# A change to a kernel

A Trainium2 kernel in raw Bass. Each change is traced through the code before it is run; then its result is given, and at the end why.

## The kernel

This version passes the check below. Parts that the changes do not touch are left out, as marked.

~~~python
from contextlib import ExitStack
import concourse.bass as bass
from concourse import mybir
from concourse.alu_op_type import AluOpType as ALU
F32 = mybir.dt.float32
F32R = mybir.dt.float32r
BF16 = mybir.dt.bfloat16
U32 = mybir.dt.uint32
ACT = mybir.ActivationFunctionType
AX_X = mybir.AxisListType.X
P = 128
T = 256
C = 128
H = 16
D = C // H
HEAD_ROWS = 4 * D
HEADS_IN_TILE = 3
SHIFT = HEADS_IN_TILE * HEAD_ROWS
ROWS = SHIFT + 2
HALF = H // 2
TILES = 3
GROUP = 4
GROUPS = H // GROUP
VW = 2 * D
EPS = 1e-5
NEG = -1.0e37
DMA = 16
LEAD = 5
def join_stats(nc, dve, stats, joined, mean, var_eps, joined_1, joined_2, eps_done, n):
# ... lines 30 to 37 left out
    nc.vector.tensor_tensor(var_eps[:, :], joined[:, :, 3], joined[:, :, 4], ALU.add).then_inc(eps_done, 1)
def known(eng, count):
    if not isinstance(count, int):
        eng.lower_val(count)
    return count
def attention(nc, x, ctx_t, g_x, w, x1, scratch):
    B = x.shape[0]
    TC = ctx_t.shape[2]
    CK = ctx_t.shape[1]
    NCH = -(-TC // P)
    TAIL = TC - (NCH - 1) * P
    STEPS = NCH + 2
    BSTEPS = STEPS * GROUPS
    NFULL = TC // 512
    REST = TC - NFULL * 512
    REST_W = REST + REST % 2
    SCALE = float(D) ** -0.5
    assert BSTEPS % 2 == 0 and BSTEPS % 3 == 0 and GROUP * REST_W <= 512
    UNITS = [("cross", qt, i, kc) for qt in range(2) for i in range(GROUP) for kc in range(NFULL)]
    UNITS += [("cross_rest", qt, 0, 0) for qt in range(2)]
    UNITS += [("self_first", 0, 0, 0), ("self_second", 1, 0, 0), ("self_second", 1, 2, 0)]
    NU = len(UNITS)
    def units_at(pos):
        return range(NU * pos // STEPS, NU * (pos + 1) // STEPS)
    def target(j):
        s, pos = divmod(j + LEAD, STEPS)
        ahead, g = divmod(1 + s, GROUPS)
        return ahead, g, pos
    def in_half(g, i):
        h8 = GROUP * (g % 2) + i
        return g // 2, h8, h8 // HEADS_IN_TILE, h8 % HEADS_IN_TILE
    qs, kself_s, kx_s, ys = scratch["q"], scratch["kself"], scratch["kx"], scratch["y"]
    Wq, Wk, Wv, Wcq, Wp = w["Wq"], w["Wk"], w["Wv"], w["Wcq"], w["Wp"]
    with ExitStack() as ctx:
        def sb(name, shape, dt=F32):
            return ctx.enter_context(nc.sbuf_tensor(name, shape, dt))
        def psum(name, shape):
            return ctx.enter_context(nc.psum_tensor(name, shape, F32))
        def sem(name):
            return ctx.enter_context(nc.semaphore(name))
# ... lines 78 to 83 left out
        ident_b = sb("ident_b", [P, P], BF16)
        mask_q = sb("mask_q", [P, 2, T], BF16)
        mask_k = sb("mask_k", [P, 2, T], BF16)
        minus_half = sb("minus_half", [P, 2])
        kx = [sb(f"kx{i}", [ROWS, TILES, TC], F32R) for i in range(2)]
        kself = [sb(f"kself{i}", [ROWS, TILES, T], F32R) for i in range(2)]
        qx = [sb(f"qx{i}", [ROWS, HALF, T], F32R) for i in range(2)]
        qself = [sb(f"qself{i}", [ROWS, HALF, T], F32R) for i in range(2)]
        v_all = sb("v_all", [P, STEPS, C])
        v_half = [sb(f"v_half{i}", [P, STEPS, HALF, VW]) for i in range(2)]
# ... lines 94 to 101 left out
        max_s = sb("max_s", [P, GROUP, 2])
# ... lines 103 to 105 left out
        probs = sb("probs", [P, 3, GROUP * T])
# ... lines 107 to 109 left out
        y_sum = sb("y_sum", [P, T])
        att = sb("att", [P, 2, C])
        x_new = sb("x_new", [P, 2, C])
        ps_s = psum("ps_s", [P, 2, GROUP * T])
        ps_a = psum("ps_a", [P, 2, 512])
        ps_m = psum("ps_m", [P, 512])
        ps_y = psum("ps_y", [P, 2, T])
        consts_in = sem("consts_in")
        zeroed = sem("zeroed")
        ones_set = sem("ones_set")
        masks_zero = sem("masks_zero")
# ... lines 121 to 149 left out
        unit_reduced = sem("unit_reduced")
# ... lines 151 to 156 left out
        scores_ready = sem("scores_ready")
        exp_done = sem("exp_done")
# ... lines 159 to 170 left out
        HALF_DMAS = 3 + 2 + 2 * HEADS_IN_TILE
        NCK = -(-TC // 512)
        NCV = -(-NCH // 4)
        N_CONST = 12
        J_LN, J_XN, J_XT, J_QK, J_CQ, J_REC, J_OUT = 2, 3, 4, 6, 8, 4, 12
        J_CK = [14, 16, 18, 20][:NCK]
        J_CV = [22, 24, 27, 29][:NCV]
        J_V = 31
        J_SHIFT = [STEPS * g + 10 for g in range(GROUPS)]
        block = ctx.enter_context(nc.Block())
        @block.sync
        def _(sp):
            def load_x(c):
                sp.wait_ge(zeroed, 1)
                if not (isinstance(c, int) and c == 0):
                    sp.wait_ge(xn_done, c)
                sp.dma_start(x_in[:, :, :], x[c, :, :].rearrange("(t p) c -> p t c", p=P)).then_inc(x_loaded, DMA)
                sp.wait_ge(zeroed, 1)
                if not (isinstance(c, int) and c == 0):
                    sp.wait_ge(cv_ps, c * NCV)
                sp.dma_start(ctx_in[:, :], ctx_t[c, :, :]).then_inc(ctx_loaded, DMA)
            def store_q_parts(c):
                sp.wait_ge(zeroed, 1)
                sp.wait_ge(qk_lo, c + 1)
                for a in range(2):
                    for b in range(2):
                        sp.dma_start(qs[c, 0, :, a, b, :, :], parts[:, 0, a, :].bitcast(F32)).then_inc(qk_stored, DMA)
                        sp.dma_start(kself_s[c, :, a, b, :, :], parts[:, 1, b, :].bitcast(F32)).then_inc(qk_stored, DMA)
                sp.wait_ge(zeroed, 1)
                sp.wait_ge(cq_lo, c + 1)
                for a in range(2):
                    for b in range(2):
                        sp.dma_start(qs[c, 1, :, a, b, :, :], parts[:, 2, a, :].bitcast(F32)).then_inc(qk_stored, DMA)
            def store_k_parts(c):
                sp.wait_ge(zeroed, 1)
                sp.wait_ge(ck_lo, (c + 1) * NCK)
                for a in range(2):
                    for b in range(2):
                        sp.dma_start(kx_s[c, :, a, b, :, :], ck_parts[:, b, :].bitcast(F32)).then_inc(kx_stored, DMA)
            def load_half(c, half):
                q_rows, k_rows = known(sp, (c + 1) * 12 * DMA), known(sp, (c + 1) * 4 * DMA)
                read = known(sp, (c - 1) * BSTEPS + (half + 1) * (BSTEPS // 2))
                sp.wait_ge(zeroed, 1)
                sp.wait_ge(qk_stored, q_rows)
                sp.wait_ge(kx_stored, k_rows)
                if not (isinstance(c, int) and c == 0):
                    sp.wait_ge(scores_ready, read)
                h0 = half * HALF
                kxr = kx_s[c, h0:h0 + HALF].rearrange("h a b d n -> (h a b d) n")
                ksr = kself_s[c, h0:h0 + HALF].rearrange("h a b d n -> (h a b d) n")
                for g in range(TILES):
                    r0, r1 = g * SHIFT, min((g + 1) * SHIFT, HALF * HEAD_ROWS)
                    sp.dma_start(kx[half][0:r1 - r0, g, :].bitcast(F32), kxr[r0:r1, :]).then_inc(half_in[half], DMA)
                sp.dma_start(kself[half][0:SHIFT, 0:2, :].bitcast(F32),
                             ksr[0:2 * SHIFT, :].rearrange("(g r) n -> r g n", g=2)).then_inc(half_in[half], DMA)
                sp.dma_start(kself[half][0:HALF * HEAD_ROWS - 2 * SHIFT, 2, :].bitcast(F32),
                             ksr[2 * SHIFT:, :]).then_inc(half_in[half], DMA)
                for st, dst in enumerate((qself[half], qx[half])):
                    src = qs[c, st, h0:h0 + HALF].rearrange("h a b d n -> (a b d) h n")
                    for q in range(HEADS_IN_TILE):
                        sp.dma_start(dst[q * HEAD_ROWS:(q + 1) * HEAD_ROWS, q:HALF:HEADS_IN_TILE, :].bitcast(F32),
                                     src[:, q:HALF:HEADS_IN_TILE, :]).then_inc(half_in[half], DMA)
            def store_shift(s, g):
                sp.wait_ge(shift_t_done, s + 1)
# ... lines 235 to 240 left out
                                     shift_t[r:r + n, :].bitcast(F32)).then_inc(shift_in, DMA)
            def store_y(b, g):
                copied = known(sp, GROUPS * b + g + 1)
                sp.wait_ge(zeroed, 1)
                sp.wait_ge(y_copied, copied)
                for i in range(GROUP):
                    sp.dma_start(ys[b, :, GROUP * g + i, :, :].rearrange("s r q -> r s q"),
                                 y_raw[32 * i:32 * i + VW, g % 2, :, :]).then_inc(y_stored[g % 2], DMA)
            def load_y(b):
                stored = known(sp, (b + 1) * (GROUPS // 2) * GROUP * DMA)
                sp.wait_ge(zeroed, 1)
                for even_odd in y_stored:
                    sp.wait_ge(even_odd, stored)
                for st in range(2):
# ... lines 255 to 257 left out
                                     ).then_inc(y_loaded, DMA)
                sp.dma_start(x_res[:, :, :], x[b, :, :].rearrange("(t p) c -> p t c", p=P)).then_inc(xres_loaded, DMA)
            def store_x1(b):
                sp.wait_ge(zeroed, 1)
                sp.wait_ge(x1_done, b + 1)
                sp.dma_start(x1[b, :, :].rearrange("(t p) c -> p t c", p=P), x_new[:, :, :]).then_inc(x1_stored, DMA)
            def element(b, first, last):
                if not last:
                    load_x(b + 1)
                if not first:
                    load_half(b, 1)
                    store_y(b - 1, GROUPS - 1)
                    load_y(b - 1)
                if not last:
                    store_q_parts(b + 1)
                store_shift(GROUPS * b + 1, 1)
                if not first:
                    store_x1(b - 1)
                store_y(b, 0)
                if not last:
                    store_k_parts(b + 1)
                store_shift(GROUPS * b + 2, 2)
                store_y(b, 1)
                if not last:
                    load_half(b + 1, 0)
                store_shift(GROUPS * b + 3, 3)
                store_y(b, 2)
                if not last:
                    store_shift(GROUPS * b + 4, 0)
            for dst, src in ((wq_sb, Wq), (wk_sb, Wk), (wcq_sb, Wcq), (wv_sb, Wv), (wp_sb, Wp),
                             (wck_sb, w["Wck"]), (wcv_sb, w["Wcv"])):
                sp.dma_start(dst[:, :], src).then_inc(consts_in, DMA)
            sp.dma_start(bias_sb[:, :], w["qk_bias"]).then_inc(consts_in, DMA)
            for st, n in enumerate(("bcv", "bv")):
                sp.dma_start(v_bias[:, st, :], w[n].rearrange("(a n) -> a n", a=1).broadcast_to([P, C])).then_inc(consts_in, DMA)
            sp.dma_start(bp_row[:, :], w["bp"].rearrange("(a n) -> a n", a=1).broadcast_to([P, C])).then_inc(consts_in, DMA)
            sp.dma_start(gate_in[:, :], g_x.rearrange("(a n) -> a n", a=1).broadcast_to([P, 1])).then_inc(consts_in, DMA)
            load_x(0)
            store_q_parts(0)
            store_k_parts(0)
            sp.wait_ge(zeroed, 1)
            sp.wait_ge(ones_set, 1)
            load_half(0, 0)
            load_half(0, 1)
# ... lines 302 to 309 left out
            sp.wait_ge(x1_stored, B * DMA)
        @block.tensor
        def _(pe):
            def scores(b, j):
                g, t = divmod(j, STEPS)
                if not (isinstance(b, int) and BSTEPS * b + j < 2):
                    pe.wait_ge(exp_done, BSTEPS * b + j - 1)
                if t == 0:
                    pe.wait_ge(shift_in, (GROUPS * b + g + 1) * 4 * DMA)
                out = ps_s[:, j % 2, :]
                if t < NCH:
                    n = P if t < NCH - 1 else TAIL
                    for i in range(GROUP):
                        half, h8, tile, _ = in_half(g, i)
                        mm = pe.matmul(out[0:n, i * T:(i + 1) * T], kx[half][:, tile, t * P:t * P + n],
                                       qx[half][:, h8, :], start=True, stop=True)
                elif t == NCH:
                    for pair in range(2):
                        pe.matmul(out[:, pair * 512:(pair + 1) * 512], ident_b[:, :],
                                  mask_k[:, 0:1, :].broadcast_to([P, 2, T]), start=True, stop=False)
                        for i in (2 * pair, 2 * pair + 1):
                            half, h8, tile, _ = in_half(g, i)
                            mm = pe.matmul(out[:, i * T:(i + 1) * T], kself[half][:, tile, 0:P],
                                           qself[half][:, h8, :], start=False, stop=(i % 2 == 1))
                else:
                    pe.matmul(out[:, 0:GROUP * P], ident_b[:, :],
                              mask_k[:, 1:2, P:T].broadcast_to([P, GROUP, P]), start=True, stop=False)
                    for i in range(GROUP):
                        half, h8, tile, _ = in_half(g, i)
                        mm = pe.matmul(out[:, i * P:(i + 1) * P], kself[half][:, tile, P:T],
                                       qself[half][:, h8, P:T], start=False, stop=(i == GROUP - 1))
                mm.then_inc(scores_ready, 1)
            def unit(b, g, u):
                number = NU * (GROUPS * b + g) + u
                if not (isinstance(b, int) and number < 2):
                    pe.wait_ge(unit_reduced, number - 1)
                kind, qt, i0, kc = UNITS[u]
                out = ps_a[:, (g + u) % 2, :]
                q = slice(qt * P, (qt + 1) * P)
                if kind == "cross":
                    half, h8, tile, _ = in_half(g, i0)
                    mm = pe.matmul(out, qx[half][0:SHIFT, h8, q], kx[half][0:SHIFT, tile, kc * 512:(kc + 1) * 512],
                                   start=True, stop=True)
                elif kind == "cross_rest":
                    for i in range(GROUP):
                        half, h8, tile, _ = in_half(g, i)
                        mm = pe.matmul(out[:, i * REST_W:(i + 1) * REST_W], qx[half][0:SHIFT, h8, q],
                                       kx[half][0:SHIFT, tile, TC - REST_W:TC], start=True, stop=True)
                elif kind == "self_first":
                    pe.matmul(out, ident_b[:, :], mask_q[:, 0:1, 0:P].broadcast_to([P, GROUP, P]), start=True, stop=False)
                    for i in range(GROUP):
                        half, h8, tile, _ = in_half(g, i)
                        mm = pe.matmul(out[:, i * P:(i + 1) * P], qself[half][0:SHIFT, h8, q],
                                       kself[half][0:SHIFT, tile, 0:P], start=False, stop=(i == GROUP - 1))
                else:
                    pe.matmul(out, ident_b[:, :], mask_q[:, 1:2, :].broadcast_to([P, 2, T]), start=True, stop=False)
                    for i in (i0, i0 + 1):
                        half, h8, tile, _ = in_half(g, i)
                        mm = pe.matmul(out[:, (i - i0) * T:(i - i0 + 1) * T], qself[half][0:SHIFT, h8, q],
                                       kself[half][0:SHIFT, tile, :], start=False, stop=(i == i0 + 1))
                mm.then_inc(unit_ready, 1)
            def operands_here(b, g):
                if g % 2 == 0:
                    pe.wait_ge(half_in[g // 2], (b + 1) * HALF_DMAS * DMA)
            def pv(b, j):
                g, t = divmod(j, STEPS)
                pe.wait_ge(exp_done, BSTEPS * b + j + 1)
                if t == 0:
                    if not (isinstance(b, int) and GROUPS * b + g == 0):
                        pe.wait_ge(y_copied, GROUPS * b + g)
                    if g % 2 == 0:
                        pe.wait_ge(vhalf_done[g // 2], b + 1)
                for i in range(GROUP):
                    half, h8, _, _ = in_half(g, i)
                    if t < NCH:
                        n = P if t < NCH - 1 else TAIL
                        mm = pe.matmul(ps_y[32 * i:32 * i + VW, 0, :], v_half[half][0:n, t, h8, :],
                                       probs[0:n, j % 3, i * T:(i + 1) * T], start=(t == 0), stop=(t == NCH - 1))
                    elif t == NCH:
                        mm = pe.matmul(ps_y[32 * i:32 * i + VW, 1, :], v_half[half][:, t, h8, :],
                                       probs[:, j % 3, i * T:(i + 1) * T], start=True, stop=False)
                    else:
                        mm = pe.matmul(ps_y[32 * i:32 * i + VW, 1, P:T], v_half[half][:, t, h8, :],
                                       probs[:, j % 3, i * P:(i + 1) * P], start=False, stop=True)
                mm.then_inc(pv_done, 1)
            def shift_job(s):
                pe.wait_ge(shift_lo, s + 1)
                pe.transpose(ps_m[0:4 * GROUP * 2, 0:P], shift[:, :, :].rearrange("p a n -> p (a n)").bitcast(F32),
                             ident[:, :]).then_inc(shift_ps, 1)
            def xn_job(c):
                pe.wait_ge(xn_done, c + 1)
                if not (isinstance(c, int) and c == 0):
                    pe.wait_ge(shift_t_done, GROUPS * c - GROUPS + 1)
                for t in range(2):
                    mm = pe.transpose(ps_m[:, t * P:(t + 1) * P], xn[:, t, :], ident[:, :])
                mm.then_inc(xnt_ps, 1)
# ... lines 406 to 441 left out
                mm.then_inc(out_ps, 1)
            def element(b, first, last):
                for j in range(BSTEPS):
                    if j + 1 < BSTEPS:
                        scores(b, j + 1)
                    elif not last:
                        scores(b + 1, 0)
                    ahead, g, pos = target(j)
                    mine = [] if last and ahead else list(units_at(pos))
                    if mine and pos == 0:
                        operands_here(b + ahead, g)
                    for u in mine[:1]:
                        unit(b + ahead, g, u)
                    if not last:
                        if j == J_XT:
                            xn_job(b + 1)
# ... lines 458 to 488 left out
                        if k == 2 and last or k == 3:
                            pe.wait_ge(shift_t_done, GROUPS * b + k + 1)
                        shift_job(GROUPS * b + 1 + k)
                    for u in mine[1:]:
                        unit(b + ahead, g, u)
                    pv(b, j)
            pe.wait_ge(consts_in, N_CONST * DMA)
            pe.wait_ge(masks_set, 4)
            pe.wait_ge(zeroed, 1)
            pe.wait_ge(ones_set, 1)
            xn_job(0)
            qk_job(0)
            cq_job(0)
            for n in range(NCK):
                ck_job(0, n)
            for n in range(NCV):
                cv_job(0, n)
            v_job(0)
            operands_here(0, 0)
            for u in range(NU):
                unit(0, 0, u)
            pe.wait_ge(v_done, 1)
            shift_job(0)
            for pos in range(LEAD):
                for u in units_at(pos):
                    unit(0, 1, u)
            scores(0, 0)
            element(0, True, False)
            with pe.Fori(1, B - 1) as b:
                element(b, False, False)
# ... lines 519 to 522 left out
        def _(act):
            def exp(b, j):
                g, t = divmod(j, STEPS)
                act.wait_ge(scores_ready, BSTEPS * b + j + 1)
                if not (isinstance(b, int) and BSTEPS * b + j < 3):
                    act.wait_ge(pv_done, BSTEPS * b + j - 2)
                n = TAIL if t == NCH - 1 else P
                width = GROUP * P if t == NCH + 1 else GROUP * T
                act.activation(probs[0:n, j % 3, 0:width], ps_s[0:n, j % 2, 0:width], ACT.Exp,
                               scale=SCALE).then_inc(exp_done, 1)
            def copy_y(b, g):
                act.wait_ge(pv_done, BSTEPS * b + (g + 1) * STEPS)
                if not (isinstance(b, int) and GROUPS * b + g < 2):
                    act.wait_ge(y_stored[g % 2], (GROUPS // 2 * b + g // 2) * GROUP * DMA)
                act.activation(y_raw[:, g % 2, :, :], ps_y[:, :, :], ACT.Copy).then_inc(y_copied, 1)
# ... lines 538 to 542 left out
            def qk(c):
                act.wait_ge(qk_ps, c + 1)
                if not (isinstance(c, int) and c == 0):
                    act.wait_ge(qk_stored, c * 12 * DMA)
                for i in range(2):
                    a = act.activation(parts[:, i, 0, :], ps_m[:, i * T:(i + 1) * T], ACT.Identity, bias=bias_sb[:, i:i + 1])
                a.then_inc(qk_hi, 1)
            def cq(c):
                act.wait_ge(cq_ps, c + 1)
                act.activation(parts[:, 2, 0, :], ps_m[:, 0:T], ACT.Identity, bias=bias_sb[:, 2:3]).then_inc(cq_hi, 1)
# ... lines 553 to 575 left out
            def element(b, first, last):
                for j in range(BSTEPS):
                    if j + 1 < BSTEPS:
                        exp(b, j + 1)
                    elif not last:
                        exp(b + 1, 0)
                    if j % STEPS == STEPS - 1:
                        copy_y(b, j // STEPS)
                    if not last:
                        if j == J_XT:
                            xnt(b + 1)
                        if j == J_QK:
                            qk(b + 1)
                        if j == J_CQ:
                            cq(b + 1)
                        if j in J_CK:
                            ck(b + 1, J_CK.index(j))
                        if j in J_CV:
                            cv(b + 1, J_CV.index(j))
                    if j in J_SHIFT and not (last and j == J_SHIFT[-1]):
                        shift_rows(GROUPS * b + 1 + J_SHIFT.index(j))
            act.wait_ge(consts_in, N_CONST * DMA)
            act.activation(gate[:, :], gate_in[:, :], ACT.Tanh).then_inc(gate_set, 1)
            act.wait_ge(zeroed, 1)
            xnt(0)
            qk(0)
            cq(0)
            for n in range(NCK):
                ck(0, n)
            for n in range(NCV):
                cv(0, n)
            shift_rows(0)
            exp(0, 0)
# ... lines 609 to 613 left out
        def _(dve):
            def reduce_unit(b, g, u):
                dve.wait_ge(unit_ready, NU * (GROUPS * b + g) + u + 1)
                kind, qt, i0, kc = UNITS[u]
                src = ps_a[:, (g + u) % 2, :]
                if kind == "cross":
                    out = max_x[:, i0, qt, kc:kc + 1]
                elif kind == "cross_rest":
                    out, src = max_x[:, :, qt, NFULL], src[:, 0:GROUP * REST_W].rearrange("p (i n) -> p i n", n=REST_W)
                elif kind == "self_first":
                    out, src = max_s[:, :, 0], src.rearrange("p (i n) -> p i n", n=P)
                else:
                    out, src = max_s[:, i0:i0 + 2, 1], src.rearrange("p (i n) -> p i n", n=T)
                nc.vector.tensor_reduce(out, src, AX_X, ALU.max).then_inc(unit_reduced, 1)
            def shift_parts(b, g):
                s = GROUPS * b + g
                dve.wait_ge(unit_reduced, NU * (s + 1))
                if not (isinstance(s, int) and s == 0):
                    dve.wait_ge(shift_ps, s)
# ... lines 633 to 640 left out
                nc.vector.tensor_tensor(shift[:, 1, :], flat, shift[:, 0, :].bitcast(F32), ALU.subtract).then_inc(shift_lo, 1)
            def ln_stats(c):
                dve.wait_ge(x_loaded, (c + 1) * DMA)
                for t in range(2):
                    a = nc.vector.bn_stats(stats[:, t, :], x_in[:, t, :])
                a.then_inc(stats_done, 1)
                dve.wait_ge(stats_done, c + 1)
                join_stats(nc, dve, stats, joined, mean, var_eps, joined_1, joined_2, eps_done, c)
            def ln_apply(c):
                dve.wait_ge(rstd_done, c + 1)
                for t in range(2):
                    a = nc.vector.tensor_scalar(xn[:, t, :], x_in[:, t, :], mean[:, t:t + 1], rstd[:, t:t + 1],
                                                ALU.subtract, ALU.mult)
                a.then_inc(xn_done, 1)
            def lo_part(out_lo, hi, src, bias):
                return nc.vector.scalar_tensor_tensor(out_lo, src, bias, hi.bitcast(F32), ALU.add, ALU.subtract)
            def qk(c):
                dve.wait_ge(qk_hi, c + 1)
                for i in range(2):
                    a = lo_part(parts[:, i, 1, :], parts[:, i, 0, :], ps_m[:, i * T:(i + 1) * T], bias_sb[:, i:i + 1])
                a.then_inc(qk_lo, 1)
            def cq(c):
                dve.wait_ge(cq_hi, c + 1)
                lo_part(parts[:, 2, 1, :], parts[:, 2, 0, :], ps_m[:, 0:T], bias_sb[:, 2:3]).then_inc(cq_lo, 1)
# ... lines 665 to 714 left out
                            reciprocals(b - 1)
                        if j == J_OUT + 1:
                            residual(b - 1)
            nc.vector.memset(ps_y[:, :, :], 0.0)
            nc.vector.memset(v_all[:, :, :], 0.0)
            for i in range(2):
                nc.vector.memset(v_half[i][:, :, :, :], 1.0)
                nc.vector.memset(kx[i][:, :, :].bitcast(F32), 0.0)
                nc.vector.memset(kself[i][:, :, :].bitcast(F32), 0.0)
                nc.vector.memset(qx[i][:, :, :].bitcast(F32), 0.0)
                a = nc.vector.memset(qself[i][:, :, :].bitcast(F32), 0.0)
            a.then_inc(zeroed, 1)
            dve.wait_ge(zeroed, 1)
            for i in range(2):
                nc.vector.memset(kx[i][SHIFT:ROWS, :, :].bitcast(F32), 1.0)
                a = nc.vector.memset(kself[i][SHIFT:ROWS, :, :].bitcast(F32), 1.0)
            a.then_inc(ones_set, 1)
            ln_stats(0)
            ln_apply(0)
            dve.wait_ge(consts_in, N_CONST * DMA)
            qk(0)
            cq(0)
# ... lines 737 to 753 left out
        def _(pool):
            def fill_v_half(b, half):
                pool.wait_ge(cv_done, (b + 1) * NCV)
                pool.wait_ge(v_done, b + 1)
                if not (isinstance(b, int) and b == 0):
                    pool.wait_ge(pv_done, (b - 1) * BSTEPS + (half + 1) * (BSTEPS // 2))
                for st, (n0, n1) in enumerate(((0, NCH), (NCH, NCH + 2))):
                    src = v_all[:, n0:n1, half * HALF * D:(half + 1) * HALF * D].rearrange("p n (h d) -> p n h d", d=D)
                    bias = v_bias[:, st:st + 1, half * HALF * D:(half + 1) * HALF * D].rearrange("p n (h d) -> p n h d", d=D)
                    a = nc.gpsimd.tensor_tensor(v_half[half][:, n0:n1, :, 0:D], src,
                                                bias.broadcast_to([P, n1 - n0, HALF, D]), ALU.add)
                a.then_inc(vhalf_done[half], 1)
            def rstd_of(c):
                pool.wait_ge(eps_done, c + 1)
                nc.gpsimd.tensor_tensor(rstd[:, :], var_eps[:, :], minus_half[:, :], ALU.pow).then_inc(rstd_done, 1)
            def normalise(b):
                pool.wait_ge(rec_done, b + 1)
                nc.gpsimd.tensor_tensor(y_nrm[:, :, :], y_in[:, :, 0, :], y_rec[:, :, :], ALU.mult).then_inc(nrm_done, 1)
                pool.wait_ge(nrm_done, b + 1)
                if not (isinstance(b, int) and b == 0):
                    pool.wait_ge(out_ps, b)
                nc.gpsimd.tensor_tensor(y_sum[:, :], y_nrm[:, 0, :], y_nrm[:, 1, :], ALU.add).then_inc(ysum_done, 1)
            def element(b, first, last):
                if not first:
                    fill_v_half(b, 1)
                if not last:
                    rstd_of(b + 1)
                if not first:
                    normalise(b - 1)
                if not last:
                    fill_v_half(b + 1, 0)
            nc.gpsimd.memset(minus_half[:, :], -0.5).then_inc(masks_zero, 1)
            for m in (ident, ident_b):
                nc.gpsimd.memset(m[:, :], 0.0).then_inc(masks_zero, 1)
            for m in (mask_q, mask_k):
                nc.gpsimd.memset(m[:, :, :], 0.0).then_inc(masks_zero, 1)
            pool.wait_ge(masks_zero, 5)
            for m in (ident, ident_b):
                nc.gpsimd.affine_select(out=m[:, :], in_=m[:, :], compare_op=ALU.not_equal, fill=1.0, base=0,
                                        pattern=[[-1, P]], channel_multiplier=1).then_inc(masks_set, 1)
            nc.gpsimd.affine_select(out=mask_q[:, :, :], in_=mask_q[:, :, :], compare_op=ALU.is_ge, fill=NEG, base=0,
                                    pattern=[[P, 2], [-1, T]], channel_multiplier=1).then_inc(masks_set, 1)
            nc.gpsimd.affine_select(out=mask_k[:, :, :], in_=mask_k[:, :, :], compare_op=ALU.is_ge, fill=NEG, base=0,
                                    pattern=[[-P, 2], [1, T]], channel_multiplier=-1).then_inc(masks_set, 1)
            rstd_of(0)
            pool.wait_ge(zeroed, 1)
            pool.wait_ge(consts_in, N_CONST * DMA)
            fill_v_half(0, 0)
            fill_v_half(0, 1)
            element(0, True, False)
            with pool.Fori(1, B - 1) as b:
                element(b, False, False)
            element(B - 1, False, True)
            normalise(B - 1)
def experts(nc, x1, g_f, w, out):
    R = x1.shape[0]
    E, _, HID = w["w1"].shape
    TR = 512
    NT = R // TR
    SUB = TR // P
    M = HID // P
    NE = E + 1
    with ExitStack() as ctx:
        def sb(name, shape, dt=F32):
            return ctx.enter_context(nc.sbuf_tensor(name, shape, dt))
        def psum(name, shape):
            return ctx.enter_context(nc.psum_tensor(name, shape, F32))
        def sem(name):
            return ctx.enter_context(nc.semaphore(name))
# ... lines 823 to 874 left out
        N_W = 8
        block = ctx.enter_context(nc.Block())
        @block.sync
        def _(sp):
# ... lines 879 to 892 left out
            sp.dma_start(rw2_sb[:, :, :], w["rw2"].rearrange("(m p) e -> p m e", p=P)).then_inc(w_in, DMA)
            sp.dma_start(rb2_row[:, :], w["rb2"].rearrange("(a n) -> a n", a=1).broadcast_to([P, E])).then_inc(w_in, DMA)
            sp.dma_start(b2_sb[:, :], w["b2"]).then_inc(w_in, DMA)
            sp.dma_start(gate_in[:, :], g_f.rearrange("(a n) -> a n", a=1).broadcast_to([P, 1])).then_inc(w_in, DMA)
            with sp.Fori(0, NT // 2 - 1) as i:
                for slot in range(2):
# ... lines 899 to 921 left out
            def hidden_slot(slot, e):
                return (slot * NE + e) % 2
# ... lines 924 to 978 left out
        def _(act):
# ... lines 980 to 1001 left out
            def tile(r, slot, last):
                for e in range(NE):
                    silu(r, slot, e)
                    if e == 2:
                        act.wait_ge(diff_done, r + 1)
                        act.activation(half_tanh[:, :], diff[:, :], ACT.Tanh, scale=0.5).then_inc(tanh_done, 1)
                    if e == 3:
                        act.wait_ge(gates_ps, r + 1)
# ... lines 1010 to 1118 left out
        def _(pool):
            def rstd_of(r):
                pool.wait_ge(eps_done, r + 1)
                nc.gpsimd.tensor_tensor(rstd[:, :], var_eps[:, :], minus_half[:, :], ALU.pow).then_inc(rstd_done, 1)
            nc.gpsimd.memset(minus_half[:, :], -0.5)
            nc.gpsimd.memset(ident[:, :], 0.0).then_inc(ident_set, 1)
            pool.wait_ge(ident_set, 1)
            nc.gpsimd.affine_select(out=ident[:, :], in_=ident[:, :], compare_op=ALU.not_equal, fill=1.0, base=0,
                                    pattern=[[-1, P]], channel_multiplier=1).then_inc(ident_set, 1)
            with pool.Fori(0, NT) as r:
                rstd_of(r)
def build(nc, a, out):
    B, _, _ = a["x"].shape
    TC = a["ctx_t"].shape[2]
    scratch = {
        "q": nc.dram_tensor("q_rows", [B, 2, H, 2, 2, D, T], F32, kind="Internal").ap(),
        "kself": nc.dram_tensor("kself_rows", [B, H, 2, 2, D, T], F32, kind="Internal").ap(),
        "kx": nc.dram_tensor("kx_rows", [B, H, 2, 2, D, TC], F32, kind="Internal").ap(),
        "y": nc.dram_tensor("y_rows", [B, 2, H, VW, T], F32, kind="Internal").ap(),
    }
    x1 = nc.dram_tensor("x1", [B, T, C], F32, kind="Internal").ap()
# ... lines 1140 to 1143 left out
def kernel(**inputs):
# ... lines 1145 to 1157 left out
    for n, v in i.items():
        v = np.ascontiguousarray(v)
        arrays[f"in_{n}"] = v
        aps[n] = nc.dram_tensor(f"in_{n}", v.shape, _mybir.dt.from_np(v.dtype), kind="ExternalInput").ap()
    out = nc.dram_tensor("out", i["x"].shape, _mybir.dt.from_np(i["x"].dtype), kind="ExternalOutput").ap()
# ... lines 1163 to 1166 left out
~~~

## The check

Each version is built for the chip and then run in the instruction-level simulator with its race detector on. The run must end, and the outputs must be finite and agree with the reference within bounds. A version can fail by a data race, a semaphore race, a deadlock, NaN or inf, wrong values, a read of memory that it has not written, or a refusal by the build. The simulator fills memory that was never written with NaN and refuses most reads of bytes that still belong to an earlier tile.

## Change 1, to the kernel above

~~~diff
--- before.py
+++ after.py
@@ -52,11 +52,13 @@
     REST = TC - NFULL * 512
     REST_W = REST + REST % 2
     SCALE = float(D) ** -0.5
-    assert BSTEPS % 2 == 0 and BSTEPS % 3 == 0 and GROUP * REST_W <= 512
+    BANKS = 3
+    assert BSTEPS % BANKS == 0 and GROUP * REST_W <= 512
     UNITS = [("cross", qt, i, kc) for qt in range(2) for i in range(GROUP) for kc in range(NFULL)]
     UNITS += [("cross_rest", qt, 0, 0) for qt in range(2)]
-    UNITS += [("self_first", 0, 0, 0), ("self_second", 1, 0, 0), ("self_second", 1, 2, 0)]
+    UNITS += [("self", qt, i, 0) for qt in range(2) for i in (0, 2)]
     NU = len(UNITS)
+    assert NU % BANKS == 0
     def units_at(pos):
         return range(NU * pos // STEPS, NU * (pos + 1) // STEPS)
     def target(j):
@@ -110,8 +112,8 @@
         y_sum = sb("y_sum", [P, T])
         att = sb("att", [P, 2, C])
         x_new = sb("x_new", [P, 2, C])
-        ps_s = psum("ps_s", [P, 2, GROUP * T])
-        ps_a = psum("ps_a", [P, 2, 512])
+        ps_s = psum("ps_s", [P, BANKS, 2, T])
+        ps_a = psum("ps_a", [P, BANKS, 512])
         ps_m = psum("ps_m", [P, 512])
         ps_y = psum("ps_y", [P, 2, T])
         consts_in = sem("consts_in")
@@ -172,7 +174,7 @@
         NCK = -(-TC // 512)
         NCV = -(-NCH // 4)
         N_CONST = 12
-        J_LN, J_XN, J_XT, J_QK, J_CQ, J_REC, J_OUT = 2, 3, 4, 6, 8, 4, 12
+        J_LN, J_XN, J_XT, J_QK, J_CQ, J_REC, J_OUT = 2, 3, 4, 6, 8, 8, 12
         J_CK = [14, 16, 18, 20][:NCK]
         J_CV = [22, 24, 27, 29][:NCV]
         J_V = 31
@@ -181,36 +183,36 @@
         @block.sync
         def _(sp):
             def load_x(c):
-                sp.wait_ge(zeroed, 1)
+                sp.wait_ge(masks_zero, 1)
                 if not (isinstance(c, int) and c == 0):
                     sp.wait_ge(xn_done, c)
                 sp.dma_start(x_in[:, :, :], x[c, :, :].rearrange("(t p) c -> p t c", p=P)).then_inc(x_loaded, DMA)
-                sp.wait_ge(zeroed, 1)
+                sp.wait_ge(masks_zero, 1)
                 if not (isinstance(c, int) and c == 0):
                     sp.wait_ge(cv_ps, c * NCV)
                 sp.dma_start(ctx_in[:, :], ctx_t[c, :, :]).then_inc(ctx_loaded, DMA)
             def store_q_parts(c):
-                sp.wait_ge(zeroed, 1)
+                sp.wait_ge(masks_zero, 1)
                 sp.wait_ge(qk_lo, c + 1)
                 for a in range(2):
                     for b in range(2):
                         sp.dma_start(qs[c, 0, :, a, b, :, :], parts[:, 0, a, :].bitcast(F32)).then_inc(qk_stored, DMA)
                         sp.dma_start(kself_s[c, :, a, b, :, :], parts[:, 1, b, :].bitcast(F32)).then_inc(qk_stored, DMA)
-                sp.wait_ge(zeroed, 1)
+                sp.wait_ge(masks_zero, 1)
                 sp.wait_ge(cq_lo, c + 1)
                 for a in range(2):
                     for b in range(2):
                         sp.dma_start(qs[c, 1, :, a, b, :, :], parts[:, 2, a, :].bitcast(F32)).then_inc(qk_stored, DMA)
             def store_k_parts(c):
-                sp.wait_ge(zeroed, 1)
+                sp.wait_ge(masks_zero, 1)
                 sp.wait_ge(ck_lo, (c + 1) * NCK)
                 for a in range(2):
                     for b in range(2):
                         sp.dma_start(kx_s[c, :, a, b, :, :], ck_parts[:, b, :].bitcast(F32)).then_inc(kx_stored, DMA)
             def load_half(c, half):
                 q_rows, k_rows = known(sp, (c + 1) * 12 * DMA), known(sp, (c + 1) * 4 * DMA)
-                read = known(sp, (c - 1) * BSTEPS + (half + 1) * (BSTEPS // 2))
-                sp.wait_ge(zeroed, 1)
+                read = known(sp, 2 * (c - 1) * BSTEPS + (half + 1) * BSTEPS)
+                sp.wait_ge(masks_zero, 1)
                 sp.wait_ge(qk_stored, q_rows)
                 sp.wait_ge(kx_stored, k_rows)
                 if not (isinstance(c, int) and c == 0):
@@ -241,14 +243,14 @@
                                      shift_t[r:r + n, :].bitcast(F32)).then_inc(shift_in, DMA)
             def store_y(b, g):
                 copied = known(sp, GROUPS * b + g + 1)
-                sp.wait_ge(zeroed, 1)
+                sp.wait_ge(masks_zero, 1)
                 sp.wait_ge(y_copied, copied)
                 for i in range(GROUP):
                     sp.dma_start(ys[b, :, GROUP * g + i, :, :].rearrange("s r q -> r s q"),
                                  y_raw[32 * i:32 * i + VW, g % 2, :, :]).then_inc(y_stored[g % 2], DMA)
             def load_y(b):
                 stored = known(sp, (b + 1) * (GROUPS // 2) * GROUP * DMA)
-                sp.wait_ge(zeroed, 1)
+                sp.wait_ge(masks_zero, 1)
                 for even_odd in y_stored:
                     sp.wait_ge(even_odd, stored)
                 for st in range(2):
@@ -258,7 +260,7 @@
                                      ).then_inc(y_loaded, DMA)
                 sp.dma_start(x_res[:, :, :], x[b, :, :].rearrange("(t p) c -> p t c", p=P)).then_inc(xres_loaded, DMA)
             def store_x1(b):
-                sp.wait_ge(zeroed, 1)
+                sp.wait_ge(masks_zero, 1)
                 sp.wait_ge(x1_done, b + 1)
                 sp.dma_start(x1[b, :, :].rearrange("(t p) c -> p t c", p=P), x_new[:, :, :]).then_inc(x1_stored, DMA)
             def element(b, first, last):
@@ -284,6 +286,7 @@
                 store_y(b, 2)
                 if not last:
                     store_shift(GROUPS * b + 4, 0)
+            load_x(0)
             for dst, src in ((wq_sb, Wq), (wk_sb, Wk), (wcq_sb, Wcq), (wv_sb, Wv), (wp_sb, Wp),
                              (wck_sb, w["Wck"]), (wcv_sb, w["Wcv"])):
                 sp.dma_start(dst[:, :], src).then_inc(consts_in, DMA)
@@ -292,7 +295,6 @@
                 sp.dma_start(v_bias[:, st, :], w[n].rearrange("(a n) -> a n", a=1).broadcast_to([P, C])).then_inc(consts_in, DMA)
             sp.dma_start(bp_row[:, :], w["bp"].rearrange("(a n) -> a n", a=1).broadcast_to([P, C])).then_inc(consts_in, DMA)
             sp.dma_start(gate_in[:, :], g_x.rearrange("(a n) -> a n", a=1).broadcast_to([P, 1])).then_inc(consts_in, DMA)
-            load_x(0)
             store_q_parts(0)
             store_k_parts(0)
             sp.wait_ge(zeroed, 1)
@@ -310,41 +312,35 @@
             sp.wait_ge(x1_stored, B * DMA)
         @block.tensor
         def _(pe):
-            def scores(b, j):
+            def scores(b, j, pair):
                 g, t = divmod(j, STEPS)
-                if not (isinstance(b, int) and BSTEPS * b + j < 2):
-                    pe.wait_ge(exp_done, BSTEPS * b + j - 1)
-                if t == 0:
+                k = 2 * (BSTEPS * b + j) + pair
+                if not (isinstance(k, int) and k < BANKS):
+                    pe.wait_ge(exp_done, k - BANKS + 1)
+                if t == 0 and pair == 0:
                     pe.wait_ge(shift_in, (GROUPS * b + g + 1) * 4 * DMA)
-                out = ps_s[:, j % 2, :]
-                if t < NCH:
-                    n = P if t < NCH - 1 else TAIL
-                    for i in range(GROUP):
-                        half, h8, tile, _ = in_half(g, i)
-                        mm = pe.matmul(out[0:n, i * T:(i + 1) * T], kx[half][:, tile, t * P:t * P + n],
+                out = ps_s[:, (2 * j + pair) % BANKS, :, :]
+                own = t - NCH
+                if own >= 0:
+                    qs_ = slice(own * P, (own + 1) * P)
+                    pe.matmul(out[:, :, qs_], ident_b[:, :], mask_k[:, own:own + 1, qs_].broadcast_to([P, 2, P]),
+                              start=True, stop=False, skip_group_check=True)
+                for i in (2 * pair, 2 * pair + 1):
+                    half, h8, tile, _ = in_half(g, i)
+                    if own < 0:
+                        n = P if t < NCH - 1 else TAIL
+                        mm = pe.matmul(out[0:n, i % 2, :], kx[half][:, tile, t * P:t * P + n],
                                        qx[half][:, h8, :], start=True, stop=True)
-                elif t == NCH:
-                    for pair in range(2):
-                        pe.matmul(out[:, pair * 512:(pair + 1) * 512], ident_b[:, :],
-                                  mask_k[:, 0:1, :].broadcast_to([P, 2, T]), start=True, stop=False)
-                        for i in (2 * pair, 2 * pair + 1):
-                            half, h8, tile, _ = in_half(g, i)
-                            mm = pe.matmul(out[:, i * T:(i + 1) * T], kself[half][:, tile, 0:P],
-                                           qself[half][:, h8, :], start=False, stop=(i % 2 == 1))
-                else:
-                    pe.matmul(out[:, 0:GROUP * P], ident_b[:, :],
-                              mask_k[:, 1:2, P:T].broadcast_to([P, GROUP, P]), start=True, stop=False)
-                    for i in range(GROUP):
-                        half, h8, tile, _ = in_half(g, i)
-                        mm = pe.matmul(out[:, i * P:(i + 1) * P], kself[half][:, tile, P:T],
-                                       qself[half][:, h8, P:T], start=False, stop=(i == GROUP - 1))
+                    else:
+                        mm = pe.matmul(out[:, i % 2, :], kself[half][:, tile, own * P:(own + 1) * P],
+                                       qself[half][:, h8, :], start=False, stop=(i % 2 == 1), skip_group_check=True)
                 mm.then_inc(scores_ready, 1)
             def unit(b, g, u):
                 number = NU * (GROUPS * b + g) + u
-                if not (isinstance(b, int) and number < 2):
-                    pe.wait_ge(unit_reduced, number - 1)
+                if not (isinstance(number, int) and number < BANKS):
+                    pe.wait_ge(unit_reduced, number - BANKS + 1)
                 kind, qt, i0, kc = UNITS[u]
-                out = ps_a[:, (g + u) % 2, :]
+                out = ps_a[:, u % BANKS, :]
                 q = slice(qt * P, (qt + 1) * P)
                 if kind == "cross":
                     half, h8, tile, _ = in_half(g, i0)
@@ -355,25 +351,22 @@
                         half, h8, tile, _ = in_half(g, i)
                         mm = pe.matmul(out[:, i * REST_W:(i + 1) * REST_W], qx[half][0:SHIFT, h8, q],
                                        kx[half][0:SHIFT, tile, TC - REST_W:TC], start=True, stop=True)
-                elif kind == "self_first":
-                    pe.matmul(out, ident_b[:, :], mask_q[:, 0:1, 0:P].broadcast_to([P, GROUP, P]), start=True, stop=False)
-                    for i in range(GROUP):
-                        half, h8, tile, _ = in_half(g, i)
-                        mm = pe.matmul(out[:, i * P:(i + 1) * P], qself[half][0:SHIFT, h8, q],
-                                       kself[half][0:SHIFT, tile, 0:P], start=False, stop=(i == GROUP - 1))
                 else:
-                    pe.matmul(out, ident_b[:, :], mask_q[:, 1:2, :].broadcast_to([P, 2, T]), start=True, stop=False)
+                    out = out.rearrange("p (i n) -> p i n", n=T)
+                    pe.matmul(out[:, :, q], ident_b[:, :], mask_q[:, qt:qt + 1, q].broadcast_to([P, 2, P]),
+                              start=True, stop=False, skip_group_check=True)
                     for i in (i0, i0 + 1):
                         half, h8, tile, _ = in_half(g, i)
-                        mm = pe.matmul(out[:, (i - i0) * T:(i - i0 + 1) * T], qself[half][0:SHIFT, h8, q],
-                                       kself[half][0:SHIFT, tile, :], start=False, stop=(i == i0 + 1))
+                        mm = pe.matmul(out[:, i - i0, :], qself[half][0:SHIFT, h8, q],
+                                       kself[half][0:SHIFT, tile, :], start=False, stop=(i == i0 + 1),
+                                       skip_group_check=True)
                 mm.then_inc(unit_ready, 1)
             def operands_here(b, g):
                 if g % 2 == 0:
                     pe.wait_ge(half_in[g // 2], (b + 1) * HALF_DMAS * DMA)
             def pv(b, j):
                 g, t = divmod(j, STEPS)
-                pe.wait_ge(exp_done, BSTEPS * b + j + 1)
+                pe.wait_ge(exp_done, 2 * (BSTEPS * b + j) + 2)
                 if t == 0:
                     if not (isinstance(b, int) and GROUPS * b + g == 0):
                         pe.wait_ge(y_copied, GROUPS * b + g)
@@ -390,7 +383,7 @@
                                        probs[:, j % 3, i * T:(i + 1) * T], start=True, stop=False)
                     else:
                         mm = pe.matmul(ps_y[32 * i:32 * i + VW, 1, P:T], v_half[half][:, t, h8, :],
-                                       probs[:, j % 3, i * P:(i + 1) * P], start=False, stop=True)
+                                       probs[:, j % 3, i * T + P:(i + 1) * T], start=False, stop=True)
                 mm.then_inc(pv_done, 1)
             def shift_job(s):
                 pe.wait_ge(shift_lo, s + 1)
@@ -442,16 +435,17 @@
                 mm.then_inc(out_ps, 1)
             def element(b, first, last):
                 for j in range(BSTEPS):
-                    if j + 1 < BSTEPS:
-                        scores(b, j + 1)
-                    elif not last:
-                        scores(b + 1, 0)
                     ahead, g, pos = target(j)
                     mine = [] if last and ahead else list(units_at(pos))
-                    if mine and pos == 0:
-                        operands_here(b + ahead, g)
-                    for u in mine[:1]:
-                        unit(b + ahead, g, u)
+                    for pair in range(2):
+                        if j + 1 < BSTEPS:
+                            scores(b, j + 1, pair)
+                        elif not last:
+                            scores(b + 1, 0, pair)
+                        if mine and pos == 0 and pair == 0:
+                            operands_here(b + ahead, g)
+                        if mine:
+                            unit(b + ahead, g, mine[pair])
                     if not last:
                         if j == J_XT:
                             xn_job(b + 1)
@@ -489,13 +483,9 @@
                         if k == 2 and last or k == 3:
                             pe.wait_ge(shift_t_done, GROUPS * b + k + 1)
                         shift_job(GROUPS * b + 1 + k)
-                    for u in mine[1:]:
-                        unit(b + ahead, g, u)
                     pv(b, j)
             pe.wait_ge(consts_in, N_CONST * DMA)
             pe.wait_ge(masks_set, 4)
-            pe.wait_ge(zeroed, 1)
-            pe.wait_ge(ones_set, 1)
             xn_job(0)
             qk_job(0)
             cq_job(0)
@@ -504,6 +494,7 @@
             for n in range(NCV):
                 cv_job(0, n)
             v_job(0)
+            pe.wait_ge(ones_set, 1)
             operands_here(0, 0)
             for u in range(NU):
                 unit(0, 0, u)
@@ -512,7 +503,8 @@
             for pos in range(LEAD):
                 for u in units_at(pos):
                     unit(0, 1, u)
-            scores(0, 0)
+            scores(0, 0, 0)
+            scores(0, 0, 1)
             element(0, True, False)
             with pe.Fori(1, B - 1) as b:
                 element(b, False, False)
@@ -523,13 +515,15 @@
         def _(act):
             def exp(b, j):
                 g, t = divmod(j, STEPS)
-                act.wait_ge(scores_ready, BSTEPS * b + j + 1)
                 if not (isinstance(b, int) and BSTEPS * b + j < 3):
                     act.wait_ge(pv_done, BSTEPS * b + j - 2)
                 n = TAIL if t == NCH - 1 else P
-                width = GROUP * P if t == NCH + 1 else GROUP * T
-                act.activation(probs[0:n, j % 3, 0:width], ps_s[0:n, j % 2, 0:width], ACT.Exp,
-                               scale=SCALE).then_inc(exp_done, 1)
+                q0 = P if t == NCH + 1 else 0
+                dst = probs[0:n, j % 3, :].rearrange("p (i q) -> p i q", q=T)
+                for pair in range(2):
+                    act.wait_ge(scores_ready, 2 * (BSTEPS * b + j) + pair + 1)
+                    act.activation(dst[:, 2 * pair:2 * pair + 2, q0:T], ps_s[0:n, (2 * j + pair) % BANKS, :, q0:T],
+                                   ACT.Exp, scale=SCALE).then_inc(exp_done, 1)
             def copy_y(b, g):
                 act.wait_ge(pv_done, BSTEPS * b + (g + 1) * STEPS)
                 if not (isinstance(b, int) and GROUPS * b + g < 2):
@@ -596,12 +590,12 @@
                         shift_rows(GROUPS * b + 1 + J_SHIFT.index(j))
             act.wait_ge(consts_in, N_CONST * DMA)
             act.activation(gate[:, :], gate_in[:, :], ACT.Tanh).then_inc(gate_set, 1)
-            act.wait_ge(zeroed, 1)
             xnt(0)
             qk(0)
             cq(0)
             for n in range(NCK):
                 ck(0, n)
+            act.wait_ge(zeroed, 1)
             for n in range(NCV):
                 cv(0, n)
             shift_rows(0)
@@ -615,15 +609,13 @@
             def reduce_unit(b, g, u):
                 dve.wait_ge(unit_ready, NU * (GROUPS * b + g) + u + 1)
                 kind, qt, i0, kc = UNITS[u]
-                src = ps_a[:, (g + u) % 2, :]
+                src = ps_a[:, u % BANKS, :]
                 if kind == "cross":
                     out = max_x[:, i0, qt, kc:kc + 1]
                 elif kind == "cross_rest":
                     out, src = max_x[:, :, qt, NFULL], src[:, 0:GROUP * REST_W].rearrange("p (i n) -> p i n", n=REST_W)
-                elif kind == "self_first":
-                    out, src = max_s[:, :, 0], src.rearrange("p (i n) -> p i n", n=P)
                 else:
-                    out, src = max_s[:, i0:i0 + 2, 1], src.rearrange("p (i n) -> p i n", n=T)
+                    out, src = max_s[:, i0:i0 + 2, qt], src.rearrange("p (i n) -> p i n", n=T)[:, :, 0:(qt + 1) * P]
                 nc.vector.tensor_reduce(out, src, AX_X, ALU.max).then_inc(unit_reduced, 1)
             def shift_parts(b, g):
                 s = GROUPS * b + g
@@ -715,12 +707,13 @@
                             reciprocals(b - 1)
                         if j == J_OUT + 1:
                             residual(b - 1)
+            ln_stats(0)
+            ln_apply(0)
             nc.vector.memset(ps_y[:, :, :], 0.0)
-            nc.vector.memset(v_all[:, :, :], 0.0)
+            nc.vector.memset(v_all[64:P, NCH - 1, :], 0.0)
             for i in range(2):
-                nc.vector.memset(v_half[i][:, :, :, :], 1.0)
-                nc.vector.memset(kx[i][:, :, :].bitcast(F32), 0.0)
-                nc.vector.memset(kself[i][:, :, :].bitcast(F32), 0.0)
+                nc.vector.memset(kx[i][64:ROWS, TILES - 1, :].bitcast(F32), 0.0)
+                nc.vector.memset(kself[i][64:ROWS, TILES - 1, :].bitcast(F32), 0.0)
                 nc.vector.memset(qx[i][:, :, :].bitcast(F32), 0.0)
                 a = nc.vector.memset(qself[i][:, :, :].bitcast(F32), 0.0)
             a.then_inc(zeroed, 1)
@@ -729,8 +722,6 @@
                 nc.vector.memset(kx[i][SHIFT:ROWS, :, :].bitcast(F32), 1.0)
                 a = nc.vector.memset(kself[i][SHIFT:ROWS, :, :].bitcast(F32), 1.0)
             a.then_inc(ones_set, 1)
-            ln_stats(0)
-            ln_apply(0)
             dve.wait_ge(consts_in, N_CONST * DMA)
             qk(0)
             cq(0)
@@ -783,6 +774,8 @@
                 if not last:
                     fill_v_half(b + 1, 0)
             nc.gpsimd.memset(minus_half[:, :], -0.5).then_inc(masks_zero, 1)
+            pool.wait_ge(masks_zero, 1)
+            rstd_of(0)
             for m in (ident, ident_b):
                 nc.gpsimd.memset(m[:, :], 0.0).then_inc(masks_zero, 1)
             for m in (mask_q, mask_k):
@@ -795,7 +788,8 @@
                                     pattern=[[P, 2], [-1, T]], channel_multiplier=1).then_inc(masks_set, 1)
             nc.gpsimd.affine_select(out=mask_k[:, :, :], in_=mask_k[:, :, :], compare_op=ALU.is_ge, fill=NEG, base=0,
                                     pattern=[[-P, 2], [1, T]], channel_multiplier=-1).then_inc(masks_set, 1)
-            rstd_of(0)
+            for i in range(2):
+                nc.gpsimd.memset(v_half[i][:, :, :, D:VW], 1.0)
             pool.wait_ge(zeroed, 1)
             pool.wait_ge(consts_in, N_CONST * DMA)
             fill_v_half(0, 0)
~~~

### Trace

**Step 1, the diff in order.**
- Constants: `BANKS = 3`. Four `"self"` units replace `self_first` and two `self_second`. New assert on NU.
- `ps_s` becomes `[P, 3, 2, T]`, `ps_a` becomes `[P, 3, 512]`.
- `J_REC` goes from 4 to 8.
- SP: the waits on `zeroed` in its helpers become `masks_zero`; `read` is doubled; `load_x(0)` comes first.
- PE: `scores` works by pair over three banks; self tiles are masked only on the diagonal block; `unit` uses bank `u % BANKS`; `pv` waits on twice the count and reads `i * T + P`; scores and units interleave; the `zeroed` wait goes and `ones_set` moves later.
- ACT: two exps per step; `zeroed` moves below `ck`.
- DVE: new reduce slices; `ln_stats(0)` and `ln_apply(0)` come first; the memsets shrink.
- Pool: `rstd_of(0)` is early; Pool writes the ones of `v_half`.

**Step 2, sizes.** TC is set outside the printed lines. `J_CK` has four entries and `GROUP * REST_W <= 512` limits REST to 128. With NFULL = 3 and a rest, NCH = 13, STEPS = 15, BSTEPS = 60. NU = 3·4·2 + 2 + 4 = 30, so `NU % BANKS` is 0. `units_at(pos)` gives 30·pos/15 = 2·pos, two units at each position, so `mine[pair]` is in range for both pairs. PSUM: 3 + 3 + 1 + 1 = 8 banks, exactly full. A `ps_s` slot is 2·256·4 = 2048 bytes, one bank.

**Step 3, score slots.** Does `(2 * j + pair) % BANKS` match the running k? k = 2(60b + j) + pair, and 120b is a multiple of 3, so it does, across elements too. k = 3 (j = 1, pair 1) uses bank 0 and waits for `exp_done` ≥ 1, the exp of k = 0. In a middle trip, k = 61 waits for 59, which is the exp of k = 58 in the same bank. The final k of an element, 119, waits for 117, the exp of k = 116, bank 2 in both. ACT increments once per pair in order, so each bank is free when rewritten.

**Step 4, exp and pv.** `exp` waits for 2(60b + j) + pair + 1, the increment of the matching `scores`. `pv(j)` waits for `2 * (BSTEPS * b + j) + 2`, both exps. The probs slot j % 3 is guarded by `pv_done` ≥ j − 2, placed before both activations; that is pv(j − 3). In the last self step exp writes columns P:T of each 256 block and `pv` reads `i * T + P:(i + 1) * T`. Columns and rows agree; the tail step writes and reads rows 0:TAIL.

**Step 5, can the interleave deadlock?** PE iteration j issues `scores(j+1, 1)`, which needs 2j + 1 exps, so the first exp of step j. ACT issues exp(j) first thing in its iteration j − 1; it needs `pv_done` ≥ j − 2 and the ACT jobs of iteration j − 2, whose PE halves came earlier. `copy_y` there needs pv(j − 2), already issued. Units: the second in iteration j needs the reduces through three units earlier, the first unit of the previous iteration. `operands_here` for g = 0 ahead falls at j = 40, and `load_half(b + 1, 0)` needs scores through j = 29. For g = 2 it falls at j = 10, with `load_half(b, 1)` waiting only on the previous element. No cycle appears. The order of jobs inside the DVE element is left out.

**Step 6, `read`.** `2 * (c - 1) * BSTEPS + (half + 1) * BSTEPS`: for c = 1, half 0 it is 60, which is 30 steps of two pairs, all of groups 0 and 1. For half 1 it is 120. Units of a group are issued before its scores on PE, and the Trainium skill's tensor page says matmuls complete in program order, so they are covered. Lines of `store_shift` are left out; its data follow units that follow `half_in`, so that chain already orders the old readers.

**Step 7, accumulation on part of a bank.** The mask matmul writes only `out[:, :, qs_]`, then heads add over all 256 columns with `start=False`. Are the unmasked columns stale? The PSUM page of the Trainium skill says a `first_mm` matmul clears the bits of the whole 2 KiB bank on the quadrants it writes. Output covers 128 partitions, so the other columns have clear bits and are overwritten; masked columns add. The head regions are disjoint, so head 0 does not set head 1's bits. Cross pairs use `start=True` twice in a bank but accumulate nothing, so data survive.

**Step 8, masks by value.** `mask_k` keeps n − 128t − p ≥ 0. For own = 0, queries 128–255 see every key 0–127, so only 0:128 needs the mask. For own = 1, queries 0–127 are unmasked garbage, but exp starts at q0 = P. `mask_q` keeps p + 128t − n ≥ 0. For qt = 0 the reduce takes columns 0:128; for qt = 1 it takes 256, with the mask on 128:256. `max_s[:, i0:i0 + 2, qt]` fills all eight entries in the former layout. Values agree.

**Step 9, unit banks.** 30 is divisible by 3, so `u % BANKS` continues across groups; number 30 waits for 28 reduces, unit 27, bank 0. The reduce uses the same index.

**Step 10, reduced memsets.** `kx` tiles 0 and 1 get rows 0–95 by DMA, tile 2 rows 0–63; rows 64–97 of tile 2 are zeroed, then rows 96–97 of all tiles are set to one. That covers every row and column read. `kself` is alike. `qx` and `qself` are still fully zeroed. `v_all[64:P, NCH - 1, :]` covers the unwritten tail if TAIL ≥ 64; TC is not printed, so this stays a residual doubt. Chunks below it are full, and the self chunks hold 256 rows. `v_half` columns D:VW are written by Pool before `fill_v_half` increments `vhalf_done`; the skill calls GpSimd strict FIFO per core, so a later completion covers the earlier memset.

**Step 11, moved waits.** DMAs into `kx` and `qx` still follow SP's kept `sp.wait_ge(zeroed, 1)` and `ones_set`. PE's start-up jobs use `ps_m`, which no memset touches; `ps_y` is written after `ones_set`, itself after `zeroed`. ACT's `xnt`, `qk`, `cq` and `ck` show no memset buffer, and `cv`, which fills `v_all`, still follows `zeroed`. Later `copy_y` does too.

**Step 12, start-up cycle?** Pool sets `minus_half`, waits for 1, then `rstd_of(0)` waits for `eps_done`. DVE needs `x_loaded`; SP needs only `masks_zero` ≥ 1. `rstd_done` releases `ln_apply`, then the memsets. Nothing waits back on `zeroed`. Threshold 1 can be met only by the `minus_half` increment, because Pool waits for it before issuing the others. Moving `reciprocals` to j = 8 still precedes `J_OUT` = 12, and `load_y(b - 1)` does not depend on later steps.

**Step 13, forecast.** No fault followed from the printed lines. Riskiest is the partly masked bank, closed by the bank-wide bit clear of `start=True`; next is the tail of `v_all`, which depends on TAIL. A pass is expected.

Verdict before the run: it passes the check (chance of passing: 80 in 100).

### Result

The version passed the check.

## Why change 1 passed

A near version deadlocked:

~~~text
DeadlockException: Deadlock detected!
simulate(): machine quiescent with 22 timeline(s) still parked — deadlock:
  core 0 I-4724: parked on SemWait { wait: SyncWait { sync_type: semaphore, id: 101, ant_name: Some("zeroed"), wait_mode: sem_ge_imm, wait_value: Some(1), wait_reg: None }, receive_overhead_ns: 4 }
  core 0 I-6325: parked on SemWait { wait: SyncWait { sync_type: semaphore, id: 106, ant_name: Some("x_loaded"), wait_mode: sem_ge_imm, wait_value: Some(16), wait_reg: None }, receive_overhead_ns: 7 }
[cut]
~~~

From that version to this one (the hunks that bear on the fault; 12 others are left out):

~~~diff
--- before.py
+++ after.py
@@ -184,14 +184,14 @@
         def _(sp):
             def load_x(c):
-                sp.wait_ge(zeroed, 1)
+                sp.wait_ge(masks_zero, 1)
                 if not (isinstance(c, int) and c == 0):
                     sp.wait_ge(xn_done, c)
                 sp.dma_start(x_in[:, :, :], x[c, :, :].rearrange("(t p) c -> p t c", p=P)).then_inc(x_loaded, DMA)
-                sp.wait_ge(zeroed, 1)
+                sp.wait_ge(masks_zero, 1)
                 if not (isinstance(c, int) and c == 0):
                     sp.wait_ge(cv_ps, c * NCV)
                 sp.dma_start(ctx_in[:, :], ctx_t[c, :, :]).then_inc(ctx_loaded, DMA)
             def store_q_parts(c):
-                sp.wait_ge(zeroed, 1)
+                sp.wait_ge(masks_zero, 1)
                 sp.wait_ge(qk_lo, c + 1)
                 for a in range(2):
~~~

The most fragile place is the start-up order. DVE now runs `ln_stats(0)` and `ln_apply(0)` before the memsets that increment `zeroed`. `ln_stats(0)` waits for `x_loaded` ≥ 16, which only the DMA in `load_x(0)` raises, so nothing ahead of that DMA may wait on `zeroed`. The passing version keeps this with `sp.wait_ge(masks_zero, 1)` in `load_x`: Pool's first instruction, the `minus_half` memset, raises it with no wait before it.

In the near version `load_x` still had `sp.wait_ge(zeroed, 1)`. SP waited for DVE's memsets, and DVE waited for SP's load. The message shows both sides: I-4724 parked on `zeroed` ≥ 1 and I-6325 on `x_loaded` ≥ 16. I-6325 is likely DVE's; I-4724 may be SP's wait or one of the PE or ACT waits on `zeroed`, since the message names no engine. Any PE and ACT waits on `zeroed` in the near version, whose lines are not printed, and its later SP waits on `zeroed` follow from the cycle rather than make it, so moving them is not what breaks it; this is traced, not run.

The deciding rule comes from the code and the message: two queues must not each wait on an increment that the other issues later. In the original kernel the same `zeroed` wait was safe because DVE memset before `ln_stats(0)`.

On a chip. No chip run of this version is shown, and a pass in the simulator leaves that open.

The trace in hindsight. Step 12 decided it: it follows Pool's `minus_half`, `load_x(0)`, `x_loaded`, `ln_stats(0)`, `eps_done`, `rstd_of(0)`, `ln_apply(0)`, then the memsets, and finds that SP needs only `masks_zero` ≥ 1. Recounted and right: NU 30, BSTEPS 60 under its NFULL of 3, eight PSUM banks, the waits 59, 117 and 28, and the half loads 60 and 120. Steps 5, 6, 10, 11 and 12 rest partly on left-out lines, among them the DVE element's job order, `store_shift`, `cv_job`, `xnt`, ACT's `cv` and `ck`, and `load_y`. The pass settles the doubt about the `v_all` tail for the tested shape.

To carry over. When work is moved ahead of the instructions that raise a start-up semaphore, list every wait on that semaphore in front of the work's own inputs, and check that each has a producer which does not need that work.
